# A change to a kernel

A Trainium2 kernel in raw Bass. Each change is traced through the code before it is run; then its result is given, and at the end why.

## The kernel

This version passes the check below. Parts that the changes do not touch are left out, as marked.

~~~python
from contextlib import ExitStack
import concourse.bass as bass
from concourse import mybir
F32 = mybir.dt.float32
BF16 = mybir.dt.bfloat16
I32 = mybir.dt.int32
ALU = mybir.AluOpType
ACT = mybir.ActivationFunctionType
AX = mybir.AxisListType
P = 128
GT = 4
SB = 16
SUBS = 3
SUP = SB * SUBS
RING = 3
LEAD = 8
LEAD0 = 16
HEADC = 48
HEADM = 56
HEAD_PACE = {16: 3, 24: 8, 32: 13, 40: 18}
BIG = 1e38
FAR = float(1 << 20)
ROUND64 = 1.5 * float(1 << 29)
ROUND = 1.5 * float(1 << 23)
SLOPE = 0.2
def egat_kernel(nc, x, src, dst, edge_attr, W_ni, W_nj, W_fij, W_node, attn, bias, out):
    N, D = x.shape
    E = src.shape[0]
    L, H, _ = attn.shape
    HD = H * D
    C = D + 1
    K = C + 2 * D
    DST0, EF0 = C, C + D
    NG = -(-E // (P * GT))
    T = NG * GT
    NS = -(-T // SUP)
    NB = -(-T // SB)
    GB = SB // GT
    GS = SUP // GT
    FULL = E // T
    REST = E - FULL * T
    NQ = 125
    NCOL = N // NQ
    M = H + D
    W1 = SB + 1
    CH = C * H
    UR = CH + H
    HALF = [(0, D // 2), (D // 2, C)]
    assert NQ * NCOL == N and HD == P and FULL < P and E < P * T and NB == NS * SUBS
    def sup_w(s):
        return min(SUP, T - s * SUP)
    def sub_w(b):
        return min(SB, T - b * SB)
    def groups_to(q):
        l, s = divmod(q, NS)
        return l * NG + min((s + 1) * GS, NG)
    def scores_to(k):
        l, b = divmod(k, NB)
        return l * NG + min((b + 1) * GB, NG)
    nf_tab = nc.dram_tensor("nf_tab", (N, D), F32, kind="Internal").ap()
    ef_tab = nc.dram_tensor("ef_tab", (P * T, D), F32, kind="Internal").ap()
    edge_first = nc.dram_tensor("edge_first", (P * T, D), F32, kind="Internal").ap()
    u_tab = nc.dram_tensor("u_tab", (P * T, UR), F32, kind="Internal").ap()
    fix_tab = nc.dram_tensor("fix_tab", (N, UR), F32, kind="Internal").ap()
    run_tab = nc.dram_tensor("run_tab", (N + 1, 1), F32, kind="Internal").ap()
    FULL16 = FULL // 16 * 16
    whole = [slice(a, b) for a, b in ((0, FULL16), (FULL16, FULL)) if b > a]
    NW = len(whole)
# ... lines 69 to 73 left out
    with ExitStack() as ctx:
        def sb(name, shape, dt=F32):
            return ctx.enter_context(nc.sbuf_tensor(name, shape, dt))
        def ps(name, shape):
            return ctx.enter_context(nc.psum_tensor(name, shape, F32))
        def sem(name):
            return ctx.enter_context(nc.semaphore(name))
# ... lines 81 to 86 left out
        ef_new = sb("ef_new", [P, 2 * SUP * D])
        U = [sb(f"U{s}", [P, CH * W1]) for s in range(2)]
# ... lines 89 to 93 left out
        sc3 = [a[:, :].rearrange("p (t h) -> p t h", h=H) for a in sc]
# ... lines 95 to 97 left out
        xT = [sb(f"xT{s}", [P, GT * P]) for s in range(2)]
        f_low2 = sb("f_low", [P, 2 * GT * P])
        f_low = [f_low2[:, y * GT * P:(y + 1) * GT * P] for y in range(2)]
        lr2 = sb("lr", [P, 2 * GT * P])
        lr = [lr2[:, y * GT * P:(y + 1) * GT * P] for y in range(2)]
# ... lines 103 to 107 left out
        nf3 = nf[0:NQ, :].rearrange("q (b d) -> q b d", d=D)
        x_sb = sb("x_sb", [NQ, NCOL * D])
        w_edge = [sb(f"w_edge{l}", [K, HD]) for l in range(L)]
# ... lines 111 to 135 left out
        z3 = z[0:NQ, :].rearrange("q (b c) -> q b c", c=UR)
        s_nd = sb("s_nd", [P, NCOL * HD])
        s4 = s_nd[0:NQ, :].rearrange("q (b d h) -> q b d h", h=H, d=D)
        xT_ps2 = ps("xT_ps", [P, 2 * GT * P])
        xT_ps = [xT_ps2[:, y * GT * P:(y + 1) * GT * P] for y in range(2)]
        f_ps = [ps(f"f_ps{s}", [P, GT * P]) for s in range(3)]
        wide_ps = ps("wide_ps", [P, 2 * GT * P])
        dbc = [wide_ps[:, y * GT * P:(y + 1) * GT * P] for y in range(2)]
        wts = dbc[0][:, (C - D // 2) * W1:(C - D // 2) * W1 + H * SB]
        n_ps = wide_ps[0:NQ, 0:NCOL * D]
        runs_ps = ps("runs_ps", [P, GT * P])
        same_b = [runs_ps[:, s * SUP:(s + 1) * SUP] for s in range(2)]
        cut_b = [runs_ps[:, (2 + s) * SUP:(3 + s) * SUP] for s in range(2)]
        dcol = up[0][:, 0:T + 1].bitcast(I32)
        dcolf = up[1][:, 0:T + 1]
        xmp = jw[:, 0:P].bitcast(I32)
        first_f, next_f, node_f, part_f = (rden[:, a * NCOL:(a + 1) * NCOL] for a in range(4))
        mean = m_spread[0:NQ, 0:NCOL]
        var = m_spread[0:NQ, NCOL:2 * NCOL]
        xc = U[0][0:NQ, 0:NCOL * D].rearrange("q (b d) -> q b d", d=D)
        xsq = U[1][0:NQ, 0:NCOL * D].rearrange("q (b d) -> q b d", d=D)
        x3 = x_sb[:, :].rearrange("q (b d) -> q b d", d=D)
# ... lines 158 to 183 left out
        nf_ready = sem("nf_ready")
# ... lines 185 to 188 left out
        src_rows = [[sem(f"src_rows{s}_{a}") for a in range(GS)] for s in range(RING)]
# ... lines 190 to 217 left out
        j = sem("j")
        j_exp1 = sem("j_exp1")
        jw_turned = sem("jw_turned")
        u_in_ready = sem("u_in_ready")
        j_exp2 = sem("j_exp2")
        u_fixed = sem("u_fixed")
        fix_clear = sem("fix_clear")
        fix_in = [sem(f"fix_in{a}") for a in range(2)]
        marked = sem("marked")
        z_in = [sem(f"z_in{a}") for a in range(3)]
        nd = sem("nd")
        s_turned = sem("s_turned")
        sT_ready = sem("sT_ready")
        n_ready = sem("n_ready")
        x_out = sem("x_out")
        groups = [range(g, min(g + GT, NCOL)) for g in range(0, NCOL, GT)]
        parts = [range(0, 2), range(2, 4), range(4, len(groups))]
        part_cols = [range(groups[p[0]][0], groups[p[-1]][-1] + 1) for p in parts]
        col_part = [a for a, cols in enumerate(part_cols) for _ in cols]
        NPART = len(parts)
        assert part_cols[2][0] * D == GT * P
        JS, NDS = 11, 4 * NPART
        fix_cols = [range(0, part_cols[2][0]), range(part_cols[2][0], NCOL)]
        part_fix = [0, 0, 1]
        FIXW = SUP * D
        DB = NQ
        DSTEP = -(-D // (GS - 3))
        WI = 16 * (5 + H)
        END = NG - 10
        assert END % GB == 0 and NG == (NB - 1) * GB + 2
        REST_SUPS = -(-REST // SUP)
        def ef_loads(q):
            if q >= NS:
                return 1
            return NW + 1 if q < REST_SUPS else NW
        def ef_in_count(q):
            return 16 * sum(ef_loads(a) for a in range(q % 2, q + 1, 2))
        def visits(q, a):
            return sum((v % NS) * GS + a < NG for v in range(q % RING, q + 1, RING))
        def carry_of(u, w):
            return u[:, 0:CH * (w + 1)].rearrange("p (c t h) -> p c t h", t=w + 1, h=H)
        def ef_stores_to(q):
            return 16 * (q // 2 + 1)
        with nc.Block() as block:
            @block.sync
            def _(eng):
                def store_nf():
                    eng.dma_start(nf_tab.rearrange("(q b) c -> q (b c)", b=NCOL), nf[0:NQ, :]
                                  ).then_inc(tab_out, 16)
                def load_first(q):
                    s = q % NS
                    if q >= 2:
                        eng.wait_ge(dst_spread, (q - 1) * D)
                    eng.wait_ge(first_out, (q // NS + 1) * 16 * NCOL)
                    if q == 0:
                        eng.wait_ge(fix_clear, 16 * -(-NCOL * UR // FIXW))
                    eng.dma_start(first_st[q % 2][:, 0:sup_w(s) * D],
                                  first_blk[:, s * SUP * D:(s * SUP + sup_w(s)) * D]
                                  ).then_inc(first_in[q % 2], 16)
                def load_ef(q):
# ... lines 278 to 292 left out
                    else:
                        eng.wait_ge(ef_out[(q - NS) % 2], ef_stores_to(q - NS))
                        eng.dma_start(ef_st[q % 2][:, 0:w * D],
                                      ef_blk[:, s * SUP * D:(s * SUP + w) * D]
                                      ).then_inc(ef_in[q % 2], 16)
                def store_ef(q):
                    s = q % NS
                    w = sup_w(s)
                    eng.wait_ge(ef_ready, groups_to(q))
                    eng.dma_start(ef_blk[:, s * SUP * D:(s * SUP + w) * D],
                                  ef_new[:, (q % 2) * SUP * D:(q % 2 * SUP + w) * D]
                                  ).then_inc(ef_out[q % 2], 16)
                def store_u(k):
                    b = k % NB
                    eng.wait_ge(up_ready, 2 * k + 2)
                    w = sub_w(b)
                    eng.dma_start(u_blk[:, b * SB * UR:(b * SB + w) * UR], up[k % 2][:, 0:w * UR]
                                  ).then_inc(u_out[k % 2], 16)
# ... lines 311 to 324 left out
                eng.dma_start(src_sb[FULL:FULL + 1, 0:REST],
                              src[FULL * T:E].rearrange("(p t) -> p t", p=1)).then_inc(src_in, 16)
                eng.wait_ge(nf_ready, NPART)
                store_nf()
                eng.wait_ge(w_made, 1)
                for l in range(L):
                    eng.dma_start(w_edge[l][0:D, :], W_ni[l, :, :]).then_inc(w_in, 16)
                    eng.dma_start(w_edge[l][D:C, :], bias[l:l + 1, :]).then_inc(w_in, 16)
                    eng.dma_start(w_edge[l][DST0:EF0, :], W_nj[l, :, :]).then_inc(w_in, 16)
                    eng.dma_start(w_edge[l][EF0:K, :], W_fij[l, :, :]).then_inc(w_in, 16)
                    for h in range(H):
                        eng.dma_start(w_out[l][h * D:(h + 1) * D, h:h + 1],
# ... lines 337 to 352 left out
                for l in range(L):
# ... lines 354 to 368 left out
                    if l < L - 1:
                        load_ef(q0 + NS)
                        load_ef(q0 + NS + 1)
                    for a, cols in enumerate(fix_cols):
                        eng.wait_ge(u_fixed, (l + 1) * 16)
                        eng.dma_start(U[a][0:NQ, 0:len(cols) * UR],
                                      fix_blk[:, cols[0] * UR:(cols[-1] + 1) * UR]
                                      ).then_inc(fix_in[a], 16)
                    if l < L - 1:
                        eng.wait_ge(nf_ready, (l + 2) * NPART)
                        store_nf()
                eng.wait_ge(nf_ready, (L + 1) * NPART + 1)
                eng.dma_start(out.rearrange("(q b) d -> q (b d)", b=NCOL), x_sb[:, :]
                              ).then_inc(x_out, 16)
                eng.wait_ge(x_out, 16)
            @block.gpsimd
            def _(eng):
                eng.iota(jw[:, 0:P].bitcast(I32), pattern=[[1, P]], base=0, channel_multiplier=-1
                         ).then_inc(made, 1)
                eng.iota(first_idx[:, :], pattern=[[1, NCOL]], base=0, channel_multiplier=NCOL
                         ).then_inc(made, 1)
                eng.iota(end_get[:, :], pattern=[[0, 1]], base=0, channel_multiplier=T
                         ).then_inc(made, 1)
                eng.memset(first_st[0][:, :], 0.0).then_inc(first_zero, 1)
# ... lines 393 to 396 left out
                eng.memset(ef_st[1][:, :], 0.0).then_inc(ef_clear, 1)
                def gather_cols(l, cols):
                    for t in cols:
                        q, c = l * NS + t // SUP, t % SUP
                        if c == 0 and q >= RING:
                            eng.wait_ge(prod_done, (q - RING + 1) * SUBS)
                        n = l * NG + t // GT
                        lead = LEAD if l else LEAD0
# ... lines 405 to 408 left out
                        eng.indirect_dma_start(rows[q % RING][:, c * K:c * K + D], None,
                                               nf_tab[:, :],
                                               bass.IndirectOffsetOnAxis(
                                                   ap=src_sb[:, t:t + 1], axis=0)
                                               ).then_inc(src_rows[q % RING][c // GT], 16)
                def scatter_first(l):
                    for b in range(NCOL):
                        if b == part_cols[col_part[b]][0]:
                            eng.wait_ge(nf_ready, l * NPART + (col_part[b] + 1))
                        eng.indirect_dma_start(edge_first[:, :],
                                               bass.IndirectOffsetOnAxis(
                                                   ap=first_idx[:, b:b + 1], axis=0),
                                               nf[:, b * D:(b + 1) * D], None,
                                               bounds_check=P * T - 1, oob_is_err=False
                                               ).then_inc(first_out, 16)
                def gather_d1(l):
                    eng.wait_ge(tab_out, l * 16 + 16)
                    eng.indirect_dma_start(nf_d1[:, :], None, nf_tab[:, :],
                                           bass.IndirectOffsetOnAxis(ap=d1_idx[:, 0:1], axis=0)
                                           ).then_inc(d1_in, 16)
# ... lines 429 to 438 left out
                gather_d1(0)
                eng.wait_ge(first_clear, 16 * NS)
                scatter_first(0)
                gather_cols(0, range(HEADM, T))
                for l in range(L):
# ... lines 444 to 450 left out
                    eng.indirect_dma_start(u_end[:, :], None, u_tab[:, :],
                                           bass.IndirectOffsetOnAxis(ap=end_get[:, 0:1], axis=0)
                                           ).then_inc(end_in, 16)
                    def gather_z(a):
                        for b in part_cols[a]:
                            eng.indirect_dma_start(z[:, b * UR:(b + 1) * UR], None,
                                                   u_tab[:, :],
                                                   bass.IndirectOffsetOnAxis(
                                                       ap=last_idx[:, b:b + 1], axis=0)
                                                   ).then_inc(z_in[a], 16)
                    gather_z(0)
                    eng.wait_ge(fix_clear, 16 * -(-NCOL * UR // FIXW))
                    eng.wait_ge(j, l * JS + JS)
                    eng.indirect_dma_start(fix_tab[:, :],
                                           bass.IndirectOffsetOnAxis(ap=end_put[:, 0:1], axis=0),
                                           u_end[:, :], None,
                                           bounds_check=N - 1, oob_is_err=False
                                           ).then_inc(u_fixed, 16)
                    gather_z(1)
                    gather_z(2)
            @block.tensor
            def _(eng):
                eng.wait_ge(prep, 3)
                eng.transpose(f_ps[0][:, 0:P], jwT[:, 0:P], ident[:, :]).then_inc(lasts_t, 1)
                eng.wait_ge(prep, 7)
                eng.wait_ge(split, 3)
                for b in range(NCOL):
                    if b >= 2:
                        eng.wait_ge(counted, b - 1)
                    for c0, c1 in ((0, GT * P), (GT * P, T + 1)):
                        eng.matmul(row_ps[b % 2][:, c0:c1], holds[:, b * NQ:(b + 1) * NQ],
                                   dst_hi[:, c0:c1], start=True, stop=False)
                        mm = eng.matmul(row_ps[b % 2][:, c0:c1], holds[:, b * NQ:(b + 1) * NQ],
                                        dst_lo[:, c0:c1], start=False, stop=True)
                    mm.then_inc(row_ready, 1)
                for l in range(L):
                    n0 = l * NG
                    def turn(g):
                        n, y = n0 + g, (n0 + g) % 2
                        q, a = l * NS + g // GS, g % GS
                        if a == 0:
                            eng.wait_ge(dst_spread, (q + 1) * D)
                            eng.wait_ge(ef_put, q + 1)
                        eng.wait_ge(src_rows[q % RING][a], visits(q, a) * 16 * GT)
                        if n >= 2:
                            eng.wait_ge(xT_ready, n - 1)
                        else:
                            eng.wait_ge(counted, NCOL)
                        for u in range(GT):
                            mm = eng.transpose(xT_ps[y][0:K, u * P:(u + 1) * P],
                                               rows3[q % RING][:, a * GT + u, :], ident[:, :])
                        mm.then_inc(turned, 1)
                    def edges(g):
                        n, y = n0 + g, (n0 + g) % 2
                        eng.wait_ge(xT_ready, n + 1)
                        if n >= 3:
                            eng.wait_ge(sc_ready, n - 2)
                            eng.wait_ge(ef_ready, min(n - 2, (L - 1) * NG))
                        eng.matmul(f_ps[n % 3][:, :], w_edge[l][:, :], xT[y][0:K, :],
                                   start=True, stop=True).then_inc(f_ready, 1)
                    def scores(g):
                        n, y = n0 + g, (n0 + g) % 2
                        eng.wait_ge(lr_ready, n + 1)
                        m = M if l < L - 1 else H
                        for u in range(GT):
                            mm = eng.matmul(f_ps[n % 3][:, u * m:(u + 1) * m],
                                            lr[y][:, u * P:(u + 1) * P], w_out[l][:, 0:m],
                                            start=True, stop=True)
                        mm.then_inc(o_ready, 1)
                    eng.wait_ge(w_in, L * WI)
                    for g in range(-2, END - 2):
                        turn(g + 2)
                        if g + 1 >= 0:
                            edges(g + 1)
# ... lines 525 to 535 left out
                    scores(NG - 1)
                    eng.wait_ge(sc_ready, (l + 1) * NG)
                    eng.wait_ge(ef_ready, min(l + 1, L - 1) * NG)
                    eng.wait_ge(m_wide, (l + 1) * H)
                    for h in range(H):
                        mm = eng.transpose(f_ps[0][:, h * P:(h + 1) * P],
                                           m_spread[:, h * P:(h + 1) * P], ident[:, :])
                    mm.then_inc(m_turned, 1)
                    eng.wait_ge(j, l * JS + 4)
                    for h in range(H):
                        mm = eng.transpose(f_ps[1][:, h * P:(h + 1) * P],
                                           jw[:, h * P:(h + 1) * P], ident[:, :])
                    mm.then_inc(jw_turned, 1)
                    eng.wait_ge(j, l * JS + 5)
                    last = ((l + 1) * NB - 1) % 2
                    eng.wait_ge(up_ready, 2 * (l + 1) * NB)
                    for h in range(H):
                        mm = eng.matmul(f_ps[2][:, h * C:(h + 1) * C], jwT[:, h * P:(h + 1) * P],
                                        up3[last][:, sub_w(NB - 1) - 1, 0:CH]
                                        .rearrange("p (c h) -> p h c", h=H)[:, h, :],
                                        start=True, stop=True)
                    mm.then_inc(u_in_ready, 1)
                    def node_turn(n):
                        for a, p in enumerate(parts):
                            if n == p[0]:
                                eng.wait_ge(nd, l * NDS + 4 * (a + 1))
                        if n >= 2:
                            eng.wait_ge(sT_ready, l * len(groups) + (n - 1))
                        for u, b in enumerate(groups[n]):
                            mm = eng.transpose(xT_ps[n % 2][:, u * DB:(u + 1) * DB],
                                               s_nd[0:NQ, b * HD:(b + 1) * HD],
                                               ident[0:NQ, 0:NQ])
                        mm.then_inc(s_turned, 1)
                    for n in range(len(groups)):
                        if any(n == p[0] for p in parts):
                            node_turn(n)
                        if not any(n == p[-1] for p in parts):
                            node_turn(n + 1)
                        eng.wait_ge(sT_ready, l * len(groups) + (n + 1))
                        for u, b in enumerate(groups[n]):
                            mm = eng.matmul(n_ps[:, b * D:(b + 1) * D],
                                            xT[n % 2][:, u * DB:(u + 1) * DB],
                                            w_mean[:, l * D:(l + 1) * D],
                                            start=True, stop=True)
                        mm.then_inc(n_ready, 1)
            @block.scalar
            def _(eng):
                eng.wait_ge(normed, 6)
                eng.activation(var, var, ACT.Sqrt).then_inc(rooted, 1)
                eng.wait_ge(first_zero, 1)
# ... lines 586 to 594 left out
                for l in range(L):
                    n0 = l * NG
                    def put_ef(s):
                        q, w = l * NS + s, sup_w(s)
                        eng.wait_ge(ef_in[q % 2], ef_in_count(q))
                        if q >= RING:
                            eng.wait_ge(turned, groups_to(q - RING))
                        eng.activation(rows3[q % RING][:, 0:w, EF0:K], ef_st3[q % 2][:, 0:w, :],
                                       ACT.Copy).then_inc(ef_put, 1)
                    def take_xT(g):
                        n, y = n0 + g, (n0 + g) % 2
                        eng.wait_ge(turned, n + 1)
                        if n >= 2:
                            eng.wait_ge(f_ready, n - 1)
                        eng.activation(xT[y][0:K, :], xT_ps[y][0:K, :], ACT.Copy
                                       ).then_inc(xT_ready, 1)
                    def lower(g):
                        n, y = n0 + g, (n0 + g) % 2
                        eng.wait_ge(f_ready, n + 1)
                        if n >= 2:
                            eng.wait_ge(lr_ready, n - 1)
                        eng.activation(f_low[y], f_ps[n % 3][:, :], ACT.Copy, scale=SLOPE
                                       ).then_inc(f_low_ready, 1)
                    def take_scores(g):
                        n = n0 + g
                        k, i = l * NB + g // GB, g % GB
                        q, a = l * NS + g // GS, g % GS
                        m = M if l < L - 1 else H
                        if i == 0 and k >= 2:
                            eng.wait_ge(prod_done, k - 1)
                        eng.wait_ge(o_ready, n + 1)
                        o3 = f_ps[n % 3][:, 0:GT * m].rearrange("p (t m) -> p t m", m=m)
                        eng.activation(sc3[k % 2][:, i * GT:(i + 1) * GT, :], o3[:, :, 0:H],
                                       ACT.Copy).then_inc(sc_ready, 1)
                        if l < L - 1:
                            if a == 0 and q >= 2:
                                eng.wait_ge(ef_out[q % 2], ef_stores_to(q - 2))
                            c = ((q % 2) * SUP + a * GT) * D
                            eng.activation(ef_new[:, c:c + GT * D]
                                           .rearrange("p (t d) -> p t d", d=D),
                                           o3[:, :, H:M], ACT.Copy).then_inc(ef_ready, 1)
                    def weigh(k):
                        n = H * sub_w(k % NB)
                        eng.wait_ge(expo_done, k * 3 + 3)
                        if k:
                            eng.wait_ge(sums_done, 4 * k - 1)
                        eng.activation(wts[:, 0:n], e_wt[k % 2][:, 0:n], ACT.Exp
                                       ).then_inc(wt_ready, 1)
                    def widen(k, h):
                        if 4 * k + h >= 2:
                            eng.wait_ge(sums_done, 4 * k + h - 1)
                        w, n = sub_w(k % NB) + 1, C - D // 2
                        eng.activation(dbc[h % 2][:, 0:n * w].rearrange("p (c t) -> p c t", t=w),
                                       ed3[k % 2][:, 0:w, h:h + 1].rearrange("p t o -> p o t")
                                       .broadcast_to([P, n, w]),
                                       ACT.Exp).then_inc(dbc_ready, 1)
                    def lay_out(k):
                        s = k % 2
                        if k >= 2:
                            eng.wait_ge(u_out[s], 16 * (k // 2))
                        eng.wait_ge(sums_done, 4 * k + 4)
                        w = sub_w(k % NB)
                        eng.activation(up3[s][:, 0:w, 0:CH].rearrange("p t (c h) -> p t c h", h=H),
                                       carry_of(U[s], w)[:, :, 1:w + 1, :]
                                       .rearrange("p c t h -> p t c h"),
                                       ACT.Copy).then_inc(up_ready, 1)
                        eng.activation(up3[s][:, 0:w, CH:UR], mx3[s][:, 1:w + 1, :],
                                       ACT.Copy).then_inc(up_ready, 1)
                    put_ef(0)
                    kl = l * NB - 1
# ... lines 665 to 722 left out
                    for n in range(len(groups)):
                        w = len(groups[n]) * DB
                        eng.wait_ge(s_turned, l * len(groups) + (n + 1))
                        if n >= 2:
                            eng.wait_ge(n_ready, l * len(groups) + (n - 1))
                        eng.activation(xT[n % 2][:, 0:w], xT_ps[n % 2][:, 0:w], ACT.Copy
                                       ).then_inc(sT_ready, 1)
            @block.vector
            def _(eng):
                def wide(ap, shape):
                    return ap.broadcast_to(shape)
# ... lines 734 to 746 left out
                wide_q = [NQ, NCOL, D]
                eng.tensor_reduce(mean, x3, AX.X, ALU.add).then_inc(normed, 1)
                eng.wait_ge(normed, 1)
                eng.tensor_scalar(mean, mean, 1.0 / D, None, ALU.mult).then_inc(normed, 1)
                eng.wait_ge(normed, 2)
                mean_w = wide(mean.rearrange("q (b o) -> q b o", o=1), wide_q)
                var_w = wide(var.rearrange("q (b o) -> q b o", o=1), wide_q)
                eng.tensor_tensor(xc, x3, mean_w, ALU.subtract).then_inc(normed, 1)
                eng.wait_ge(normed, 3)
                eng.tensor_tensor(xsq, xc, xc, ALU.mult).then_inc(normed, 1)
                eng.wait_ge(normed, 4)
                eng.tensor_reduce(var, xsq, AX.X, ALU.add).then_inc(normed, 1)
                eng.wait_ge(normed, 5)
                eng.tensor_scalar(var, var, 1.0 / D, 1e-5, ALU.mult, ALU.add).then_inc(normed, 1)
                eng.wait_ge(dst_in, 16 * (2 * NW + 1))
                eng.tensor_copy(dcolf, dcol).then_inc(prep, 1)
# ... lines 763 to 770 left out
                eng.wait_ge(normed, 8)
                eng.tensor_scalar(nf3, xc, 0.0, None, ALU.max).then_inc(nf_ready, NPART)
                eng.tensor_copy(node_f, first_idx[:, :]).then_inc(prep, 1)
                eng.wait_ge(prep, 1)
                eng.wait_ge(nf_ready, NPART)
                eng.tensor_scalar(beyond, node_row, dcolf[:, 0:1], None, ALU.is_gt
                                  ).then_inc(prep, 1)
# ... lines 778 to 780 left out
                eng.tensor_scalar(dst_hi[:, 0:T], dcolf[:, 1:T + 1], ROUND64, ROUND64,
                                  ALU.add, ALU.subtract).then_inc(prep, 1)
                eng.wait_ge(prep, 7)
                eng.tensor_tensor(dst_lo[:, 0:T], dcolf[:, 1:T + 1], dst_hi[:, 0:T], ALU.subtract
# ... lines 785 to 804 left out
                eng.tensor_reduce(jwT[:, 2 * P:2 * P + D],
                                  ident[:, :].rearrange("p (h d) -> p d h", d=D),
                                  AX.X, ALU.add).then_inc(normed, 1)
                eng.wait_ge(normed, 10)
                for l in range(L):
# ... lines 810 to 836 left out
                eng.scalar_tensor_tensor(last_idx[:, :], next_f, -1.0, has_edge[:, :],
                                         ALU.add, ALU.mult).then_inc(prep, 1)
                eng.tensor_scalar(part_f, has_edge[:, :], -FAR, FAR, ALU.mult, ALU.add
                                  ).then_inc(prep, 1)
                eng.wait_ge(prep, 19)
                eng.tensor_tensor(first_idx[:, :], part_f, first_f, ALU.add).then_inc(prep, 1)
                eng.tensor_scalar(end_part[:, :], next_f, 1.0 / T, -0.5 / T - 0.5,
                                  ALU.mult, ALU.add).then_inc(marked, 1)
                eng.wait_ge(marked, 1)
                eng.tensor_scalar(end_part[:, :], end_part[:, :], ROUND, ROUND,
                                  ALU.add, ALU.subtract).then_inc(marked, 1)
                eng.wait_ge(marked, 2)
                eng.scalar_tensor_tensor(crosses[:, :], end_part[:, :], float(T), first_f,
                                         ALU.mult, ALU.is_ge).then_inc(marked, 1)
                col, here = pt[:, 0:1], pt[:, 1:2]
                eng.scalar_tensor_tensor(col, m_in[:, 0:1], -1.0, m_in[:, 1:2],
                                         ALU.add, ALU.subtract).then_inc(prep, 1)
                eng.wait_ge(prep, 21)
                eng.tensor_scalar(here, col, 0.0, None, ALU.is_ge).then_inc(prep, 1)
# ... lines 856 to 873 left out
                for l in range(L):
                    n0, k0, q0 = l * NG, l * NB, l * NS
                    sums0 = k0
                    def slice_b(s):
                        q, w = q0 + s, sup_w(s)
                        if q >= 2:
                            eng.wait_ge(dst_spread, (q - 1) * D)
                            eng.wait_ge(expo_done, 3 * SUBS * (q - 1))
                        eng.tensor_copy(same_b[q % 2][:, 0:w], same[:, s * SUP:s * SUP + w]
                                        ).then_inc(sliced, 1)
                        eng.tensor_copy(cut_b[q % 2][:, 0:w], cut[:, s * SUP:s * SUP + w]
                                        ).then_inc(sliced, 1)
                    def spread_dst(s, ds):
                        q = q0 + s
                        if ds[0] == 0:
# ... lines 889 to 893 left out
                            if q >= RING:
                                eng.wait_ge(turned, groups_to(q - RING))
                        w = sup_w(s)
                        eng.wait_ge(sliced, 2 * q + 2)
                        for d in ds:
                            before = (nf_d1[:, d:d + 1] if s == 0 else
                                      rows3[(q - 1) % RING][:, SUP - 1, DST0 + d:DST0 + d + 1])
                            eng.tensor_tensor_scan(rows3[q % RING][:, 0:w, DST0 + d],
                                                   same_b[q % 2][:, 0:w],
                                                   first3[q % 2][:, 0:w, d], before,
                                                   ALU.mult, ALU.add).then_inc(dst_spread, 1)
                    def leaky(g):
                        n, y = n0 + g, (n0 + g) % 2
                        eng.wait_ge(f_low_ready, n + 1)
                        if n >= 2:
                            eng.wait_ge(o_ready, n - 1)
                        eng.tensor_tensor(lr[y], f_ps[n % 3][:, :], f_low[y], ALU.max
                                          ).then_inc(lr_ready, 1)
                    def soften(b):
                        k, s, w = k0 + b, (k0 + b) % 2, sub_w(b)
                        i = b % SUBS
                        cb = cut_b[(q0 + b // SUBS) % 2][:, i * SB:i * SB + w]
                        eng.wait_ge(sc_ready, scores_to(k))
                        eng.wait_ge(max_done, H * k)
                        if k >= 2:
                            eng.wait_ge(up_ready, 2 * k - 2)
                            eng.wait_ge(dbc_ready, 4 * (k - 1))
                        if b:
                            eng.tensor_copy(mx3[s][:, 0, :], mx3[1 - s][:, SB, :]
                                            ).then_inc(max_begun, 1)
                        else:
                            eng.memset(mx3[s][:, 0, :], -BIG).then_inc(max_begun, 1)
                        for h in range(H):
                            eng.tensor_tensor_scan(mx3[s][:, 1:w + 1, h], cb, sc3[s][:, 0:w, h],
                                                   mx3[1 - s][:, SB, h:h + 1] if b else -BIG,
                                                   ALU.add, ALU.max).then_inc(max_done, 1)
                        eng.wait_ge(max_begun, k + 1)
                        eng.wait_ge(max_done, H * k + H)
                        eng.tensor_tensor(ed3[s][:, 1:w + 1, :], mx3[s][:, 0:w, :],
                                          mx3[s][:, 1:w + 1, :], ALU.subtract
                                          ).then_inc(expo_done, 1)
                        eng.tensor_tensor(e_wt[s][:, 0:w * H], sc[s][:, 0:w * H],
                                          mx[s][:, H:(w + 1) * H], ALU.subtract
                                          ).then_inc(expo_done, 1)
                        eng.wait_ge(expo_done, 3 * k + 1)
                        eng.tensor_tensor(ed3[s][:, 1:w + 1, :], ed3[s][:, 1:w + 1, :],
                                          wide(cb.rearrange("p (t o) -> p t o", o=1),
                                               [P, w, H]), ALU.add).then_inc(expo_done, 1)
                    def product(b):
                        k, s, w = k0 + b, (k0 + b) % 2, sub_w(b)
# ... lines 944 to 964 left out
                    def add_up(b, h):
                        k, s, w = k0 + b, (k0 + b) % 2, sub_w(b) + 1
                        uh = U[s][:, 0:CH * w].rearrange("p (x h) -> p h x", h=H)[:, h, :]
                        eng.wait_ge(dbc_ready, 4 * k + h + 1)
                        if h == 0:
                            eng.wait_ge(prod_done, k + 1)
                            eng.wait_ge(carried, k + 1)
                        for c0, c1 in HALF:
                            last = eng.tensor_tensor_scan(
                                uh[:, c0 * w:c1 * w], dbc[h % 2][:, 0:(c1 - c0) * w],
                                uh[:, c0 * w:c1 * w], 0.0, ALU.mult, ALU.add)
                        last.then_inc(sums_done, 1)
# ... lines 977 to 1035 left out
                    eng.tensor_tensor(jw3, f_ps[0][:, :].rearrange("p (h q) -> p h q", h=H),
                                      wide(apart[:, :].rearrange("p (o q) -> p o q", o=1), hpp),
                                      ALU.add).then_inc(j, 1)
                    eng.wait_ge(j, l * JS + 1)
                    eng.tensor_reduce(m_in[:, :], jw3, AX.X, ALU.max).then_inc(j, 1)
                    eng.wait_ge(j, l * JS + 2)
                    eng.tensor_tensor(jw3, jw3,
# ... lines 1043 to 1048 left out
                    eng.wait_ge(jw_turned, l + 1)
                    eng.tensor_copy(jwT[:, :], f_ps[1][:, :]).then_inc(j, 1)
                    eng.wait_ge(end_in, l * 16 + 16)
                    m_end = u_end[:, CH:UR]
# ... lines 1053 to 1064 left out
                    eng.tensor_tensor(u_in[:, :].rearrange("p (c h) -> p c h", h=H),
                                      f_ps[2][:, 0:CH].rearrange("p (h c) -> p c h", h=H),
                                      w_j[0], ALU.mult).then_inc(j, 1)
                    u_end3 = u_end[:, 0:CH].rearrange("p (c h) -> p c h", h=H)
                    eng.tensor_tensor(u_end3, u_end3, w_j[1], ALU.mult).then_inc(j, 1)
                    eng.wait_ge(j, l * JS + 10)
                    eng.tensor_tensor(u_end[:, 0:CH], u_end[:, 0:CH], u_in[:, :], ALU.add
                                      ).then_inc(j, 1)
                    rden3 = rden[0:NQ, :].rearrange("q (b h) -> q b h", h=H)
                    for a, cols in enumerate(part_cols):
                        c, n = slice(cols[0], cols[-1] + 1), len(cols)
                        eng.wait_ge(z_in[a], (l + 1) * 16 * n)
                        eng.wait_ge(fix_in[part_fix[a]], (l + 1) * 16)
                        eng.wait_ge(marked, 3)
                        f = part_fix[a]
                        c0 = c.start - fix_cols[f][0]
                        fix3 = U[f][0:NQ, 0:len(fix_cols[f]) * UR].rearrange(
                            "q (b c) -> q b c", c=UR)
                        eng.copy_predicated(z3[:, c, 0:CH],
# ... lines 1084 to 1091 left out
                                          wide(has_edge[0:NQ, c]
                                               .rearrange("q (b o) -> q b o", o=1),
                                               [NQ, n, H]), ALU.mult).then_inc(nd, 1)
                        eng.wait_ge(nd, l * NDS + (4 * a + 3))
                        eng.tensor_tensor(s4[:, c, :, :],
                                          z3[:, c, 0:HD].rearrange("q b (d h) -> q b d h", h=H),
                                          wide(rden3[:, c, :]
                                               .rearrange("q b (o h) -> q b o h", o=1),
                                               [NQ, n, D, H]), ALU.mult).then_inc(nd, 1)
                        eng.wait_ge(n_ready, l * len(groups) + (parts[a][-1] + 1))
                        eng.tensor_copy(nf3[:, c, :],
                                        n_ps[:, c.start * D:c.stop * D]
                                        .rearrange("q (b d) -> q b d", d=D)
                                        ).then_inc(nf_ready, 1)
                eng.wait_ge(nf_ready, (L + 1) * NPART)
                eng.tensor_tensor(x3, x3, nf3, ALU.add).then_inc(nf_ready, 1)
_INS = ['x', 'src', 'dst', 'edge_attr_32', 'L0_gnn_W_ni', 'L0_gnn_W_nj', 'L0_gnn_W_fij',
        'L0_gnn_W_node', 'L0_gnn_attn', 'L0_gnn_bias']
def kernel(**inputs):
    import numpy as _np
    import concourse.bacc as _bacc
    from concourse import mybir as _mybir
    from concourse.bass_utils import run_bass_kernel_spmd as _run
    nc = _bacc.Bacc("TRN2", target_bir_lowering=False, num_devices=1)
    arrays, args = {}, []
    for name in _INS:
        a = _np.ascontiguousarray(inputs[name])
        arrays[f"in_{name}_dram"] = a
        args.append(nc.dram_tensor(f"in_{name}_dram", a.shape, _mybir.dt.from_np(a.dtype),
                                   kind="ExternalInput").ap())
    args.append(nc.dram_tensor("out_0_dram", inputs['x'].shape, _mybir.dt.float32,
                               kind="ExternalOutput").ap())
    egat_kernel(nc, *args)
    r = _run(nc, [arrays], core_ids=[0])
    return r.results[0]["out_0_dram"]
~~~

## The check

Each version is built for the chip and then run in the instruction-level simulator with its race detector on. The run must end, and the outputs must be finite and agree with the reference within bounds. A version can fail by a data race, a semaphore race, a deadlock, NaN or inf, wrong values, a read of memory that it has not written, or a refusal by the build. The simulator fills memory that was never written with NaN and refuses most reads of bytes that still belong to an earlier tile.

## Change 1, to the kernel above

~~~diff
--- before.py
+++ after.py
@@ -31,8 +31,8 @@
     C = D + 1
     K = C + 2 * D
     DST0, EF0 = C, C + D
-    NG = -(-E // (P * GT))
-    T = NG * GT
+    T = -(-E // P)
+    NG = -(-T // GT)
     NS = -(-T // SUP)
     NB = -(-T // SB)
     GB = SB // GT
@@ -51,6 +51,8 @@
         return min(SUP, T - s * SUP)
     def sub_w(b):
         return min(SB, T - b * SB)
+    def grp_w(g):
+        return min(GT, T - g * GT)
     def groups_to(q):
         l, s = divmod(q, NS)
         return l * NG + min((s + 1) * GS, NG)
@@ -224,21 +226,21 @@
         fix_clear = sem("fix_clear")
         fix_in = [sem(f"fix_in{a}") for a in range(2)]
         marked = sem("marked")
-        z_in = [sem(f"z_in{a}") for a in range(3)]
+        z_in = [sem(f"z_in{a}") for a in range(4)]
         nd = sem("nd")
         s_turned = sem("s_turned")
         sT_ready = sem("sT_ready")
         n_ready = sem("n_ready")
         x_out = sem("x_out")
         groups = [range(g, min(g + GT, NCOL)) for g in range(0, NCOL, GT)]
-        parts = [range(0, 2), range(2, 4), range(4, len(groups))]
+        parts = [range(0, 2), range(2, 4), range(4, 5), range(5, len(groups))]
         part_cols = [range(groups[p[0]][0], groups[p[-1]][-1] + 1) for p in parts]
         col_part = [a for a, cols in enumerate(part_cols) for _ in cols]
         NPART = len(parts)
         assert part_cols[2][0] * D == GT * P
         JS, NDS = 11, 4 * NPART
         fix_cols = [range(0, part_cols[2][0]), range(part_cols[2][0], NCOL)]
-        part_fix = [0, 0, 1]
+        part_fix = [0, 0, 1, 1]
         FIXW = SUP * D
         DB = NQ
         DSTEP = -(-D // (GS - 3))
@@ -252,8 +254,9 @@
             return NW + 1 if q < REST_SUPS else NW
         def ef_in_count(q):
             return 16 * sum(ef_loads(a) for a in range(q % 2, q + 1, 2))
-        def visits(q, a):
-            return sum((v % NS) * GS + a < NG for v in range(q % RING, q + 1, RING))
+        def rows_sem_to(q, a):
+            return 16 * sum(grp_w((v % NS) * GS + a) for v in range(q % RING, q + 1, RING)
+                            if (v % NS) * GS + a < NG)
         def carry_of(u, w):
             return u[:, 0:CH * (w + 1)].rearrange("p (c t h) -> p c t h", t=w + 1, h=H)
         def ef_stores_to(q):
@@ -377,10 +380,12 @@
                     if l < L - 1:
                         eng.wait_ge(nf_ready, (l + 2) * NPART)
                         store_nf()
-                eng.wait_ge(nf_ready, (L + 1) * NPART + 1)
-                eng.dma_start(out.rearrange("(q b) d -> q (b d)", b=NCOL), x_sb[:, :]
-                              ).then_inc(x_out, 16)
-                eng.wait_ge(x_out, 16)
+                for a, cols in enumerate(part_cols):
+                    c = slice(cols[0] * D, (cols[-1] + 1) * D)
+                    eng.wait_ge(nf_ready, L * NPART + (a + 1))
+                    eng.dma_start(out.rearrange("(q b) d -> q (b d)", b=NCOL)[:, c], x_sb[:, c]
+                                  ).then_inc(x_out, 16)
+                eng.wait_ge(x_out, 16 * NPART)
             @block.gpsimd
             def _(eng):
                 eng.iota(jw[:, 0:P].bitcast(I32), pattern=[[1, P]], base=0, channel_multiplier=-1
@@ -466,8 +471,8 @@
                                            u_end[:, :], None,
                                            bounds_check=N - 1, oob_is_err=False
                                            ).then_inc(u_fixed, 16)
-                    gather_z(1)
-                    gather_z(2)
+                    for a in range(1, NPART):
+                        gather_z(a)
             @block.tensor
             def _(eng):
                 eng.wait_ge(prep, 3)
@@ -491,12 +496,12 @@
                         if a == 0:
                             eng.wait_ge(dst_spread, (q + 1) * D)
                             eng.wait_ge(ef_put, q + 1)
-                        eng.wait_ge(src_rows[q % RING][a], visits(q, a) * 16 * GT)
+                        eng.wait_ge(src_rows[q % RING][a], rows_sem_to(q, a))
                         if n >= 2:
                             eng.wait_ge(xT_ready, n - 1)
                         else:
                             eng.wait_ge(counted, NCOL)
-                        for u in range(GT):
+                        for u in range(grp_w(g)):
                             mm = eng.transpose(xT_ps[y][0:K, u * P:(u + 1) * P],
                                                rows3[q % RING][:, a * GT + u, :], ident[:, :])
                         mm.then_inc(turned, 1)
@@ -506,13 +511,14 @@
                         if n >= 3:
                             eng.wait_ge(sc_ready, n - 2)
                             eng.wait_ge(ef_ready, min(n - 2, (L - 1) * NG))
-                        eng.matmul(f_ps[n % 3][:, :], w_edge[l][:, :], xT[y][0:K, :],
+                        eng.matmul(f_ps[n % 3][:, 0:grp_w(g) * P], w_edge[l][:, :],
+                                   xT[y][0:K, 0:grp_w(g) * P],
                                    start=True, stop=True).then_inc(f_ready, 1)
                     def scores(g):
                         n, y = n0 + g, (n0 + g) % 2
                         eng.wait_ge(lr_ready, n + 1)
                         m = M if l < L - 1 else H
-                        for u in range(GT):
+                        for u in range(grp_w(g)):
                             mm = eng.matmul(f_ps[n % 3][:, u * m:(u + 1) * m],
                                             lr[y][:, u * P:(u + 1) * P], w_out[l][:, 0:m],
                                             start=True, stop=True)
@@ -606,14 +612,16 @@
                         eng.wait_ge(turned, n + 1)
                         if n >= 2:
                             eng.wait_ge(f_ready, n - 1)
-                        eng.activation(xT[y][0:K, :], xT_ps[y][0:K, :], ACT.Copy
+                        w = grp_w(g) * P
+                        eng.activation(xT[y][0:K, 0:w], xT_ps[y][0:K, 0:w], ACT.Copy
                                        ).then_inc(xT_ready, 1)
                     def lower(g):
                         n, y = n0 + g, (n0 + g) % 2
                         eng.wait_ge(f_ready, n + 1)
                         if n >= 2:
                             eng.wait_ge(lr_ready, n - 1)
-                        eng.activation(f_low[y], f_ps[n % 3][:, :], ACT.Copy, scale=SLOPE
+                        w = grp_w(g) * P
+                        eng.activation(f_low[y][:, 0:w], f_ps[n % 3][:, 0:w], ACT.Copy, scale=SLOPE
                                        ).then_inc(f_low_ready, 1)
                     def take_scores(g):
                         n = n0 + g
@@ -623,14 +631,15 @@
                         if i == 0 and k >= 2:
                             eng.wait_ge(prod_done, k - 1)
                         eng.wait_ge(o_ready, n + 1)
-                        o3 = f_ps[n % 3][:, 0:GT * m].rearrange("p (t m) -> p t m", m=m)
-                        eng.activation(sc3[k % 2][:, i * GT:(i + 1) * GT, :], o3[:, :, 0:H],
+                        w = grp_w(g)
+                        o3 = f_ps[n % 3][:, 0:w * m].rearrange("p (t m) -> p t m", m=m)
+                        eng.activation(sc3[k % 2][:, i * GT:i * GT + w, :], o3[:, :, 0:H],
                                        ACT.Copy).then_inc(sc_ready, 1)
                         if l < L - 1:
                             if a == 0 and q >= 2:
                                 eng.wait_ge(ef_out[q % 2], ef_stores_to(q - 2))
                             c = ((q % 2) * SUP + a * GT) * D
-                            eng.activation(ef_new[:, c:c + GT * D]
+                            eng.activation(ef_new[:, c:c + w * D]
                                            .rearrange("p (t d) -> p t d", d=D),
                                            o3[:, :, H:M], ACT.Copy).then_inc(ef_ready, 1)
                     def weigh(k):
@@ -907,7 +916,8 @@
                         eng.wait_ge(f_low_ready, n + 1)
                         if n >= 2:
                             eng.wait_ge(o_ready, n - 1)
-                        eng.tensor_tensor(lr[y], f_ps[n % 3][:, :], f_low[y], ALU.max
+                        w = grp_w(g) * P
+                        eng.tensor_tensor(lr[y][:, 0:w], f_ps[n % 3][:, 0:w], f_low[y][:, 0:w], ALU.max
                                           ).then_inc(lr_ready, 1)
                     def soften(b):
                         k, s, w = k0 + b, (k0 + b) % 2, sub_w(b)
@@ -1071,6 +1081,15 @@
                     eng.tensor_tensor(u_end[:, 0:CH], u_end[:, 0:CH], u_in[:, :], ALU.add
                                       ).then_inc(j, 1)
                     rden3 = rden[0:NQ, :].rearrange("q (b h) -> q b h", h=H)
+                    def take_nodes(a):
+                        c = slice(part_cols[a][0], part_cols[a][-1] + 1)
+                        new3 = n_ps[:, c.start * D:c.stop * D].rearrange("q (b d) -> q b d", d=D)
+                        eng.wait_ge(n_ready, l * len(groups) + (parts[a][-1] + 1))
+                        if l < L - 1:
+                            eng.tensor_copy(nf3[:, c, :], new3).then_inc(nf_ready, 1)
+                        else:
+                            eng.tensor_tensor(x3[:, c, :], x3[:, c, :], new3, ALU.add
+                                              ).then_inc(nf_ready, 1)
                     for a, cols in enumerate(part_cols):
                         c, n = slice(cols[0], cols[-1] + 1), len(cols)
                         eng.wait_ge(z_in[a], (l + 1) * 16 * n)
@@ -1098,13 +1117,9 @@
                                           wide(rden3[:, c, :]
                                                .rearrange("q b (o h) -> q b o h", o=1),
                                                [NQ, n, D, H]), ALU.mult).then_inc(nd, 1)
-                        eng.wait_ge(n_ready, l * len(groups) + (parts[a][-1] + 1))
-                        eng.tensor_copy(nf3[:, c, :],
-                                        n_ps[:, c.start * D:c.stop * D]
-                                        .rearrange("q (b d) -> q b d", d=D)
-                                        ).then_inc(nf_ready, 1)
-                eng.wait_ge(nf_ready, (L + 1) * NPART)
-                eng.tensor_tensor(x3, x3, nf3, ALU.add).then_inc(nf_ready, 1)
+                        if a:
+                            take_nodes(a - 1)
+                    take_nodes(NPART - 1)
 _INS = ['x', 'src', 'dst', 'edge_attr_32', 'L0_gnn_W_ni', 'L0_gnn_W_nj', 'L0_gnn_W_fij',
         'L0_gnn_W_node', 'L0_gnn_attn', 'L0_gnn_bias']
 def kernel(**inputs):
~~~

### Trace

1. Hunks in order.
- `T = -(-E // P)`, `NG = -(-T // GT)`: the column count is no longer rounded to 4. This touches the strides of the tables `ef_tab`, `edge_first` and `u_tab`, and also `sup_w`, `sub_w` and `REST`.
- `grp_w(g)` is new.
- `z_in` has four semaphores, `parts` four ranges, and `part_fix` is `[0, 0, 1, 1]`. `NPART` and `NDS` follow.
- `visits` becomes `rows_sem_to`.
- The output store splits into `NPART` DMAs gated on `nf_ready`.
- `gather_z` becomes a loop.
- `turn`, `edges`, `scores`, `take_xT`, `lower`, `take_scores`, `leaky` are narrowed to `grp_w` columns (`xT_ps`, `xT`, `f_ps`, `f_low`, `lr`, `sc3`, `ef_new`).
- `take_nodes(a)` is new. It reads `n_ps` and writes `nf3`, or adds into `x3` in the last layer. It runs one part late. The final whole add is removed.

2. Sizes. `part_cols[2][0] * D == GT * P` with 16 columns gives D=32. `HD == P` gives H=4, C=33, K=97, CH=132, UR=136, M=36. The split `(GT * P, T + 1)` needs T above 511, and the assert `NG == (NB - 1) * GB + 2` gives NG=12·NS-2. The smallest fit is NS=11, NG=130, old T=520, E in 66049..66559. Take new T=517 as the example.

3. Do the asserts still hold? NG = ceil(517/4) = 130, NB = ceil(517/16) = 33, NS = 11, so `NB == NS * SUBS`. END=120 is divisible by 4. FULL = E//517 = 127, below 128. `E < P * T` holds unless E is a multiple of 128; E is not printed. Nothing shown fails.

4. Last group of a layer, g=129: `grp_w` = 517-516 = 1. `turn` transposes only u=0 and `mm` is bound. `rows_sem_to` adds 16 for that group and 64 for a full one. The gather gives 16 per column t on `src_rows[q % RING][c // GT]`. For t=516, q=10 and c=36 give a=9; the wait side has a = 129 % 12 = 9. For q=10, v runs over 1, 4, 7, 10: 64·3+16 = 208, exactly what the gathers issue. In layer 1, g=9 has q=11 and slot 2; v = 2, 5, 8, 11 gives 256, and all four are full. The counts agree.

5. Does any reader of the short group look past column 0? `take_xT` copies 0:128, `edges` reads `xT[y][0:K, 0:128]`, `lower` and `leaky` use 0:128, `scores` writes `0:m`, `take_scores` reads `0:w * m`. `sc3` gets column 4 of the last sub-block, and `soften` reads `0:5` there, since `sub_w(32)` = 5. `ef_new` is filled to column 37 of the super-block, and `store_ef` stores `sup_w(10)` = 37 columns. All of it is written, and shapes match on both sides.

6. The carry and the last row: `up3[last][:, sub_w(NB - 1) - 1, 0:CH]` selects index 4, which `lay_out` writes with w=5. `product`, `load_ef`, `gather_cols` and `spread_dst` are partly left out and are not guessed at.

7. Rounding in `end_part`: (next-0.5)/517-0.5 stays at least 0.5/517, about 0.00097, from a tie. The fp32 error near 128 is about 1e-5, so the index is exact.

8. Parts. `range(5, len(groups))` needs at least 21 node columns; N is not printed. With NCOL=24, groups has 6 entries and the parts cover columns 0-7, 8-15, 16-19, 20-23. `fix_cols` splits at 16, so `part_fix` fits: part 3 has c0 = 4 in U[1]. The `z_in[a]` wait of 16·n per layer matches `gather_z`.

9. `nf_ready`: the initial increment is NPART=4. Part a of layer l gives (l+1)·4+a+1. The output waits on L·4+a+1, which is l=L-1, and `take_nodes(a)` has then added exactly those columns of `x3`. `x_out` waits for all of 64. `nf3` is not updated in the last layer, and no shown reader needs it. The output is x plus new values, as before.

10. Can the delay deadlock? Vector publishes `nd` 4(a+1) before waiting in `take_nodes(a-1)`. TensorE needs only `nd` 4a for part a-1. For n=4, both first and last of part 2, only `node_turn(4)` runs, then n=5 calls `node_turn(5)`. No cycle.

11. What does the delay remove? Formerly the sequence was: the part-0 `tensor_copy` from `n_ps`, then the part-1 vector work, then `nd`=8. TensorE's part-1 matmuls wait for `nd`, so the in-order Vector queue put the part-0 read before them. Now `nd`=8 comes first and `take_nodes(0)` follows.

12. Banks: `n_ps` is `wide_ps[0:NQ, 0:NCOL * D]`. Part 0 is fp32 columns 0:256 and part 1 is 256:512, both in the first 2 KiB bank. Does a semaphore order TensorE's group-2 matmul after Vector's read of part 0? The chain is `nd` at 8, `node_turn(2)`, `s_turned`, the ScalarE copy, `sT_ready`, then `eng.matmul(n_ps[:, b * D:(b + 1) * D]...`. None of these waits on `nf_ready`, and none is signalled by `take_nodes(0)`. The reader's `n_ready` wait orders only earlier matmuls before the read.

13. So a TensorE write to bank 0 and a VectorE read of bank 0, on the same quadrants 0-124, are unordered. The bytes differ, but the Trainium skill's PSUM page says any two engines on one bank × quadrant collide even at disjoint columns, and that guarding must be by bank. Parts 1 and 2 straddle the bank boundary at 512 and are safe. Parts 2 and 3 share bank 1: `nd`=16 precedes `take_nodes(2)`, the same fault again.

14. Does timing hide it? After `nd`, TensorE must transpose eight blocks (groups 2 and 3) and ScalarE must copy 500 columns before the matmul, while the 256-element Vector read begins at once. Actual overlap is unlikely, but that is only timing. Elsewhere the code guards by bank: `weigh` writes `wts` at columns 289 and up, disjoint from dbc[0]'s 0:289, yet waits for `sums_done` 4k-1, the end of the last dbc[0] read.

15. Reuse in the next layer: `weigh` waits `expo_done` of work that follows `take_nodes(NPART - 1)` on Vector, so ScalarE's writes to `wide_ps` stay behind the last read.

16. Weighing: the narrowing and counts close. The open fault is the unordered same-bank pair in steps 12-13, present in every layer. The forecast is a PSUM bank conflict reported as a data race; the doubt is whether the detector judges disjoint columns of a bank by missing order or by actual overlap.

Verdict before the run: it fails with a data race (chance of passing: 41 in 100).

### Result

The version failed with a data race.

~~~text
PsumBankConflict: PSUM bank conflict (core 0): PE WRITE(wide_ps) and the earlier DVE READ(wide_ps) both use PSUM bank 5, partitions 0-31, and nothing orders them: the earlier instruction is DVE instruction #1837 and engine PE is only synchronized with DVE instructions through #1836.
Prior Instruction I-30177 : DVE TensorCopy wait:S[n_ready]>=2 out=[dt.float32@nf_set:[[800, 125], [1, 256]]] in=[dt.float32@wide_ps_set:[[1024, 125], [1, 256]]]  update:S[nf_ready]++1
Current Instruction I-12467 :  PE Matmult wait:S[sT_ready]>=3 out=[dt.float32@wide_ps_set+256:[[1024, 125], [1, 32]]] in=[dt.float32@w_mean_set:[[96, 128], [1, 32]], dt.float32@xT0_set:[[512, 128], [1, 125]]] start_tensor_calc=True stop_tensor_calc=True tile_size=(128, 128) tile_position=(0, 0) 
Prior Instruction Traceback:
  File
~~~

## Trying a fix

Steps 11 to 13 found it: DVE #1837, `n_ready` >= 2, is `take_nodes(0)`; PE's `sT_ready` >= 3 matmul is group 2 at `wide_ps` +256. PE must wait for the preceding part's `nf_ready`; the loop start also covers parts 2 and 3. The traceback is cut.

~~~diff
--- before.py
+++ after.py
@@ -578,4 +578,7 @@
                         if not any(n == p[-1] for p in parts):
                             node_turn(n + 1)
+                        for a, p in enumerate(parts):
+                            if a and n == p[0]:
+                                eng.wait_ge(nf_ready, (l + 1) * NPART + a)
                         eng.wait_ge(sT_ready, l * len(groups) + (n + 1))
                         for u, b in enumerate(groups[n]):
~~~

Before part a, `nf_ready` reaches (l+1)·NPART+a exactly when `take_nodes(a - 1)` ends. That read needs only earlier matmuls, and the vector work for part a precedes it without needing PE's new matmuls, so no cycle forms. The late copy and early transposes remain. The main doubt is that the stop came in layer 0: the second layer, the split output and the left-out lines for the shorter T may hide another fault. Chance of passing: 86 in 100.

The patched version passed the check.

The run confirms that the new wait orders the late reads before the matmuls that share their bank, without a deadlock; the patched version was not run on a chip. The patch adds more order than needed. Part 2 lies in the other bank from part 1, so its wait for `take_nodes(1)` gives up an overlap that was safe. `if a and n == p[0]` could leave out part 2. The late reads and the split stores stay.

## Why change 1 failed

The deciding rule is in both the message and the Trainium skill's PSUM page: two engines are kept apart by bank and quadrant, not by address.

In the kernel before the change, the copy out of `n_ps` stood before the next part's vector work, so the in-order Vector queue and `nd` put the read before the write.

On a chip an overlap would raise `PSUM_COLLISION` and can corrupt the read. Whether the two meet in time is not run.

The trace in hindsight. Steps 11 to 13 decided it, and they hold. The recount agrees: part 0 is 8·32 = 256 columns, part 1 is 256:512, `rows_sem_to` gives 208 and 256, and `wts` starts at 17·17 = 289.

The message's row of 800 settles NCOL at 25, where step 8 used 24 as an example. There are then seven groups, and the parts start at columns 0, 8, 16 and 20, with the same bank sharing. The result settles step 16's doubt: the message gives missing order as its ground, for disjoint columns. T=517 stays an example.

Step 13's second pair, parts 2 and 3, is the same fault by the code, though no message named it; the patched version orders it too. The pass covers the code that step 6 left open on the check's inputs only, and does not show what those lines hold.

To carry over. When a PSUM access is moved later past the semaphore increment that releases another engine's work, recheck every PSUM access of that engine that is no longer ordered with it against the moved access's whole bank and quadrants, even where the columns are disjoint.
